# Macaron layer: routed expert half-steps before and after an attention stage

A Trainium2 kernel in raw Bass, and a series of changes to it. Each change is traced through the code, then its result is given.

The kernel keeps all of X in SBUF and walks it in blocks of 512 tokens: one feed-forward half-step over every block, an attention stage per batch, then a second half-step. Each step runs 18 units (2 shared, 16 routed). For each unit TensorE forms gate and up products, ScalarE applies Silu, VectorE multiplies into A or SU, VectorE or GpSimd applies a routed unit's weight from CB, and TensorE accumulates the down product in yP. Operands are split into high and low F32R parts, so each product is three matmuls. While one block is computed, the next is normalised, transposed through prepP and routed. Every engine runs its own program, and only counted semaphores order the engines against each other.

## The inputs

The reference program's inputs, by name, type and shape:

~~~text
L0_attn_x: float32 [4, 1024, 128]
L0_attn_Wqkv_w: float32 [384, 128]
L0_attn_Wqkv_b: float32 [384]
L0_attn_gn_w: float32 [128]
L0_attn_gn_b: float32 [128]
L0_attn_out_w: float32 [128, 128]
L0_attn_out_b: float32 [128]
L0_ffn_router_w: float32 [16, 128]
L0_ffn_bias: float32 [16]
L0_ffn_gate_w: float32 [16, 128, 128]
L0_ffn_up_w: float32 [16, 128, 128]
L0_ffn_down_w: float32 [16, 128, 128]
L0_ffn_sh_gate_w: float32 [128, 256]
L0_ffn_sh_up_w: float32 [128, 256]
L0_ffn_sh_down_w: float32 [256, 128]
~~~

## The kernel

This version passes the check below. Parts that the changes do not touch are left out, as marked.

~~~python
from contextlib import ExitStack
import concourse.bass as bass
from concourse import mybir
F32 = mybir.dt.float32
F32R = mybir.dt.float32r
U32 = mybir.dt.uint32
ALU = mybir.AluOpType
ACT = mybir.ActivationFunctionType
AX = mybir.AxisListType
P = 128
HEAD = 4
EPS = 1e-5
GROUPS, PER_GROUP = 4, 4
TOP_GROUPS, TOP_K = 2, 4
ROUTED_SCALE = 2.5
SHARED = 2
BLOCK = 512
TILES = BLOCK // P
NEAR_ZERO = 2.0 ** -24
def macaron_kernel(nc, x, Wqkv_w, Wqkv_b, gn_w, gn_b, out_w, out_b, router_w, bias,
                   gate_w, up_w, down_w, sh_gate_w, sh_up_w, sh_down_w, out):
    BATCH, SEQ, D = x.shape
    E = router_w.shape[0]
    UNITS = SHARED + E
    PAIR = 2 * UNITS
    BT = SEQ // P
    NBLK = BATCH * SEQ // BLOCK
    STEPS = 2 * NBLK
    PAIRS = STEPS // 2
    LAST = PAIRS - 1
    ATT0, ATT1 = 2, BATCH + 2
    LAG = 4
    SUS = 3
    SLOTS = 4
    POOL_WEIGHTED = (9, 11, 13, 15)
    ESEM = 4
    CSEM = 2
    AHEAD = 8
    ROUTE_OPS = 27
    IDENT_AT = 4
    CONSTS = 12
    ATT_OPS = 20
    assert D == P and BT * P == SEQ and NBLK == 2 * BATCH and E == GROUPS * PER_GROUP
    x_v = x.rearrange("b (p j) d -> b p j d", j=BT)
    out_v = out.rearrange("b (p h j) d -> b h p j d", h=2, j=TILES)
    ctx = ExitStack()
    with ctx:
        def sb(name, shape, dt=F32):
            return ctx.enter_context(nc.sbuf_tensor(name, shape, dt))
        def pb(name):
            return ctx.enter_context(nc.psum_tensor(name, [P, 512], F32))
        def sem(name):
            return ctx.enter_context(nc.semaphore(name))
        X = sb("X", [P, BATCH * BT, P])
        W_in = sb("W_in", [P, UNITS, 3, P])
        W_hi = sb("W_hi", [P, UNITS, 3, P], F32R)
        W_lo = sb("W_lo", [P, UNITS, 3, P], F32R)
        XT = sb("XT", [P, BLOCK])
        XT_hi = sb("XT_hi", [P, 2, BLOCK], F32R)
        XT_lo = sb("XT_lo", [P, 2, BLOCK], F32R)
        S = sb("S", [P, 2, BLOCK])
        SU = sb("SU", [P, SUS, BLOCK])
        A = sb("A", [P, SLOTS, BLOCK])
        A_hi = sb("A_hi", [P, SLOTS, BLOCK], F32R)
        A_lo = sb("A_lo", [P, SLOTS, BLOCK], F32R)
        CB = sb("CB", [P, E, BLOCK])
        YT = sb("YT", [P, BLOCK])
# ... lines 68 to 73 left out
        XN = sb("XN", [P, TILES, P])
# ... lines 75 to 90 left out
        picked = sb("picked", [P, TILES, E])
        masked = sb("masked", [P, TILES, E])
        top8 = sb("top8", [P, TILES, 8])
        idx8 = sb("idx8", [P, TILES, 8], U32)
        hot = sb("hot", [P, TILES, E, TOP_K])
        emask = sb("emask", [P, TILES, E])
        wsel = sb("wsel", [P, TILES, E])
        wsum = sb("wsum", [P, TILES])
        wrec = sb("wrec", [P, TILES])
        comb = sb("comb", [P, P])
        CT = sb("CT", [E * TILES, P])
        ones = sb("ones", [P, P])
        ident = sb("ident", [P, P])
        warm = sb("warm", [P, 1])
        half = sb("half", [P, BT])
        before = sb("before", [P, TILES, GROUPS, GROUPS])
        enum = sb("enum", [P, TILES, E, TOP_K])
        blk1 = sb("blk1", [P, P])
        blkm = sb("blkm", [P, P])
        R_in = sb("R_in", [E, P])
        RT = sb("RT", [P, E])
# ... lines 112 to 130 left out
        XA = sb("XA", [P, BT, P + 1])
        XAT = sb("XAT", [P, BT, P])
        GS = sb("GS", [P, P + 1])
        s_row = sb("s_row", [P, P])
        nmu = sb("nmu", [P, 1])
        P1 = sb("P1", [P, P])
        rv = sb("rv", [P, P])
        Gn = sb("Gn", [P, P])
# ... lines 139 to 141 left out
        AT = sb("AT", [P, P + 1])
# ... lines 143 to 148 left out
        gvar = sb("gvar", [P, 1])
        gmean = sb("gmean", [P, 1])
        grstd = sb("grstd", [P, 1])
        gsc1 = sb("gsc1", [P, 1])
        gms = sb("gms", [P, 1])
        gsh = sb("gsh", [P, 1])
        z1 = sb("z1", [P, 1])
        zb = sb("zb", [P, P])
        ATs = sb("ATs", [P, P])
        Bm = P1
        brow = Mf
        gateP = [pb("gateP0"), pb("gateP1")]
        upP = [pb("upP0"), pb("upP1")]
        yP = pb("yP")
        prepP = pb("prepP")
        backP = pb("backP")
        attP = pb("attP")
        combT = nc.dram_tensor("combT", [STEPS, E, BLOCK], F32, kind="Internal").ap()
        x_first, x_rest = sem("x_first"), sem("x_rest")
        w_in = [sem(f"w_in{i}") for i in range(1 + E // ESEM)]
        router_in, small_in = sem("router_in"), sem("small_in")
        const_seq = sem("const_seq")
        w_hi_done, w_lo_done = sem("w_hi_done"), sem("w_lo_done")
        setup_psum, setup_sb = sem("setup_psum"), sem("setup_sb")
        gate_done, up_done, down_done = sem("gate_done"), sem("up_done"), sem("down_done")
        silu_done, mul_done = sem("silu_done"), sem("mul_done")
        weighted, pool_weighted = sem("weighted"), sem("pool_weighted")
        high_done, low_done = sem("high_done"), sem("low_done")
        y_copied, y_back, x_updated = sem("y_copied"), sem("y_back"), sem("x_updated")
        stats_seq, rstd_ready, xn_ready = sem("stats_seq"), sem("rstd_ready"), sem("xn_ready")
        xt_done, xt_hi_ready, xt_lo_ready = sem("xt_done"), sem("xt_hi_ready"), sem("xt_lo_ready")
        xt_ready = sem("xt_ready")
        logits_done, silu_route, route_seq = sem("logits_done"), sem("silu_route"), sem("route_seq")
        norm_seq = sem("norm_seq")
        z_ready, row_added = sem("z_ready"), sem("row_added")
        ct_done, ct_ready, ct_stored = sem("ct_done"), sem("ct_ready"), sem("ct_stored")
        cb_in = [sem(f"cb_in{i}") for i in range(E // CSEM)]
        stored = sem("stored")
        att_seq = sem("att_seq")
        att_pow = sem("att_pow")
        att_pe = sem("att_pe")
        att_act = sem("att_act")
        xa_ready = sem("xa_ready")
        attended = sem("attended")
        block = ctx.enter_context(nc.Block())
        VE = E - len(POOL_WEIGHTED)
        POOLED = len(POOL_WEIGHTED)
        def weighted_by(step, w):
            if w in POOL_WEIGHTED:
                return pool_weighted, POOLED * step + POOL_WEIGHTED.index(w) + 1
            return weighted, VE * step + sum(v not in POOL_WEIGHTED for v in range(SHARED, w + 1))
        @block.sync
        def _(sp):
# ... lines 202 to 205 left out
            for i, w in enumerate((sh_gate_w, sh_up_w)):
                sp.dma_start(W_in[:, 0:SHARED, i, :],
                             w.rearrange("d (s f) -> d s f", s=SHARED)).then_inc(w_in[0], 16)
            sp.dma_start(W_in[:, 0:SHARED, 2, :],
                         sh_down_w.rearrange("(s f) d -> f s d", s=SHARED)).then_inc(w_in[0], 16)
            for g in range(E // ESEM):
                for i, w in enumerate((gate_w, up_w, down_w)):
# ... lines 213 to 219 left out
            for dst, src in ((Wq[:, 0:P], Wqkv_w[0:P]),
# ... lines 221 to 228 left out
                             (bob[:, :], out_b.unsqueeze(0).broadcast_to([P, P]))):
                sp.dma_start(dst, src).then_inc(small_in, 16)
            def spread_weights(t, first):
                sp.wait_ge(ct_ready, t + 1)
                sp.dma_start(combT[bass.ds(t, 1)].rearrange("o e (j p) -> (o e j) p", p=P),
                             CT[:, :]).then_inc(ct_stored, 16)
                sp.wait_ge(ct_stored, 16 * (t + 1))
                for g in range(E // CSEM):
                    if not first:
                        sp.wait_ge(high_done, UNITS * (t - 1) + SHARED + (g + 1) * CSEM)
                    src = combT[bass.ds(t, 1), g * CSEM:(g + 1) * CSEM, :]
                    sp.dma_start(CB[:, g * CSEM:(g + 1) * CSEM, :],
                                 src.broadcast_to([P, CSEM, BLOCK])).then_inc(cb_in[g], 16)
            def store(t):
                sp.wait_ge(x_updated, t + 1)
                blk = t - NBLK
                dst = out_v[bass.ds(blk // 2, 1), bass.ds(blk % 2, 1)]
                sp.dma_start(dst.rearrange("b h p j d -> (b h p) j d"),
                             X[:, bass.ds(blk * TILES, TILES), :]).then_inc(stored, 16)
            spread_weights(0, True)
# ... lines 249 to 256 left out
        def _(pool):
            def split_low(unit):
                pool.wait_ge(w_hi_done, unit + 1)
                pool.tensor_tensor(W_lo[:, unit, :, :], W_in[:, unit, :, :],
                                   W_hi[:, unit, :, :].bitcast(F32),
                                   ALU.subtract).then_inc(w_lo_done, 1)
            def split_activations(n, slot):
                pool.wait_ge(high_done, n + 1)
                pool.tensor_tensor(A_lo[:, slot, :], A[:, slot, :], A_hi[:, slot, :].bitcast(F32),
                                   ALU.subtract).then_inc(low_done, 1)
            def step_rstd(t):
                pool.wait_ge(stats_seq, 4 * (t + 1))
                pool.tensor_tensor(rstd[:, :], vareps[:, :], half[:, 0:TILES],
                                   ALU.pow).then_inc(rstd_ready, 1)
                pool.wait_ge(rstd_ready, 2 * t + 1)
                pool.tensor_tensor(shift[:, :], nmean[:, :], rstd[:, :], ALU.mult).then_inc(rstd_ready, 1)
            def next_low(t, q):
                pool.wait_ge(xt_hi_ready, t + 1)
                pool.tensor_tensor(XT_lo[:, q, :], XT[:, :], XT_hi[:, q, :].bitcast(F32),
                                   ALU.subtract).then_inc(xt_lo_ready, 1)
            pool.memset(ident[:, :], 0.0).then_inc(const_seq, 1)
            pool.memset(half[:, :], -0.5).then_inc(const_seq, 1)
            pool.memset(ones[:, :], 1.0).then_inc(const_seq, 1)
            pool.wait_ge(const_seq, 3)
            pool.affine_select(out=ident[:, :], in_=ident[:, :], compare_op=ALU.not_equal, fill=1.0,
                               base=0, pattern=[[-1, P]], channel_multiplier=1).then_inc(const_seq, 1)
            step_rstd(0)
# ... lines 284 to 298 left out
            pool.affine_select(out=heads, in_=heads, compare_op=ALU.is_ge, fill=0.0, base=HEAD - 1,
                               pattern=[[HEAD, P // HEAD], [0, HEAD]],
                               channel_multiplier=-1).then_inc(const_seq, 1)
            def pair(p, first, attention, last):
                n = PAIR * p
                for u in range(PAIR):
                    w, s = u % UNITS, u // UNITS
                    if first and u + AHEAD < UNITS:
                        split_low(u + AHEAD)
                    if w in POOL_WEIGHTED:
                        pool.wait_ge(mul_done, n + u + 1)
                        pool.wait_ge(low_done, n + u + 1 - SLOTS)
                        pool.wait_ge(cb_in[(w - SHARED) // CSEM], 16 * (2 * p + s + 1))
                        pool.tensor_tensor(A[:, u % SLOTS, :], SU[:, u % SUS, :], CB[:, w - SHARED, :],
                                           ALU.mult).then_inc(pool_weighted, 1)
                    if w == 1 and not (last and s == 1):
                        step_rstd(2 * p + s + 1)
                    if w == 7 and not (last and s == 1):
                        next_low(2 * p + s + 1, (s + 1) % 2)
                    if attention and u == 5:
                        pool.wait_ge(att_seq, ATT_OPS * (p - ATT0) + 4)
                        pool.tensor_tensor(arstd[:, :], avar[:, :], half[:, :],
                                           ALU.pow).then_inc(att_pow, 1)
                        pool.wait_ge(att_pow, 3 * (p - ATT0) + 1)
                        pool.tensor_tensor(ashift[:, :], anmean[:, :], arstd[:, :],
                                           ALU.mult).then_inc(att_pow, 1)
                    if attention and u == 30:
                        pool.wait_ge(att_seq, ATT_OPS * (p - ATT0) + 15)
                        pool.tensor_tensor(grstd[:, :], gvar[:, :], half[:, 0:1],
                                           ALU.pow).then_inc(att_pow, 1)
                    if not (first and u == 0):
                        split_activations(n + u - 1, (u - 1) % SLOTS)
# ... lines 331 to 340 left out
            pair(LAST, False, False, True)
            split_activations(PAIR * PAIRS - 1, (PAIR - 1) % SLOTS)
        @block.tensor
        def _(pe):
            def product(dst, hi_w, lo_w, hi_x, lo_x, start, stop):
                pe.matmul(dst, hi_w, hi_x, start=start, stop=False)
                pe.matmul(dst, lo_w, hi_x, start=False, stop=False)
                return pe.matmul(dst, hi_w, lo_x, start=False, stop=stop)
            def down(n, u, t):
                w = u % UNITS
                if w == 0 and not (isinstance(t, int) and t == 0):
                    pe.wait_ge(y_copied, t)
                pe.wait_ge(low_done, n + u + 1)
                product(yP[:, :], W_hi[:, w, 2, :], W_lo[:, w, 2, :], A_hi[:, u % SLOTS, :],
                        A_lo[:, u % SLOTS, :], w == 0, w == UNITS - 1).then_inc(down_done, 1)
            def transpose_back(t):
                pe.wait_ge(y_copied, t + 1)
                for j in range(TILES):
                    mm = pe.transpose(backP[:, j * P:(j + 1) * P], YT[:, j * P:(j + 1) * P], ident[:, :])
                mm.then_inc(y_back, 1)
            def transpose_next(t):
                pe.wait_ge(xn_ready, 2 * (t + 1))
                for j in range(TILES):
                    mm = pe.transpose(prepP[:, j * P:(j + 1) * P], XN[:, j, :], ident[:, :])
                mm.then_inc(xt_done, 1)
            def logits(t):
                pe.wait_ge(xt_ready, t + 1)
                for j in range(TILES):
                    mm = pe.matmul(prepP[:, j * E:(j + 1) * E], XT[:, j * P:(j + 1) * P], RT[:, :],
                                   start=True, stop=True)
                mm.then_inc(logits_done, 1)
            def transpose_weights(t):
                pe.wait_ge(route_seq, ROUTE_OPS * (t + 1))
                pe.transpose(prepP[:, 0:P], comb[:, :], ident[:, :]).then_inc(ct_done, 1)
            def attention_stage(u, b):
                v = ATT_OPS * b
                if u == 12:
                    pe.wait_ge(xa_ready, b + 1)
                    for j in range(BT):
                        mm = pe.matmul(attP[:, 0:P + 1], XA[:, j, 0:P], XA[:, j, :],
                                       start=(j == 0), stop=(j == BT - 1))
                    mm.then_inc(att_pe, 1)
                if u in (12, 15):
                    g = (u - 12) // 3
                    if g == 0:
                        pe.wait_ge(x_updated, 2 * (b + ATT0))
                    else:
                        pe.wait_ge(att_act, 6 * b + 2)
                    for j in range(TILES):
                        mm = pe.transpose(backP[:, j * P:(j + 1) * P], XA[:, g * TILES + j, 0:P], ident[:, :])
                    mm.then_inc(att_pe, 1)
                if u == 17:
                    pe.wait_ge(att_act, 6 * b + 1)
                    pe.wait_ge(att_seq, v + 5)
                    pe.matmul(attP[:, 0:P], GS[:, 0:P], WvT[:, :], start=True, stop=True)
                    pe.matmul(attP[:, P:2 * P], s_row[:, :], WvT[:, :], start=True, stop=True)
                    pe.matmul(attP[:, 2 * P:3 * P], s_row[:, :], ident[:, :],
                              start=True, stop=True).then_inc(att_pe, 1)
                if u == 19:
                    pe.wait_ge(att_seq, v + 8)
                    pe.matmul(attP[:, 0:P], WkT[:, :], P1[:, :], start=True, stop=True).then_inc(att_pe, 1)
                if u == 21:
                    pe.wait_ge(att_seq, v + 10)
                    pe.matmul(attP[:, 0:P + 1], Mm[:, :], Wq[:, :], start=True, stop=True)
                    pe.matmul(attP[:, 2 * P:3 * P], Wq[:, 0:P], Mm[:, :],
                              start=True, stop=True).then_inc(att_pe, 1)
                if u == 23:
                    pe.wait_ge(att_act, 6 * b + 5)
                    pe.matmul(attP[:, 0:P + 1], Am[:, :], Gc[:, :], start=True, stop=True).then_inc(att_pe, 1)
                if u == 26:
                    pe.wait_ge(att_seq, v + 12)
                    pe.matmul(attP[:, 2 * P:2 * P + 1], blkm[:, :], chmean[:, :],
                              start=True, stop=True).then_inc(att_pe, 1)
                if u == 28:
                    pe.wait_ge(att_seq, v + 14)
                    pe.matmul(attP[:, 3 * P:3 * P + 1], blkm[:, :], dev2[:, :],
                              start=True, stop=True).then_inc(att_pe, 1)
                if u == 32:
                    pe.wait_ge(att_seq, v + 19)
                    pe.matmul(attP[:, 0:P], ATs[:, :], WoT[:, :], start=True, stop=True)
                    pe.matmul(attP[:, P:2 * P], zb[:, :], WoT[:, :], start=True, stop=True).then_inc(att_pe, 1)
                if u == 34:
                    pe.wait_ge(att_act, 6 * b + 6)
                    pe.wait_ge(att_seq, v + 20)
                    pe.wait_ge(x_updated, 2 * (b + ATT0) + 1)
                    for g, bank in enumerate((attP, backP)):
                        for j in range(TILES):
                            mm = pe.matmul(bank[:, j * P:(j + 1) * P], XAT[:, g * TILES + j, :], Bm[:, :],
                                           start=True, stop=True)
                        mm.then_inc(att_pe, 1)
            def pair(p, first, attention, last, after=False):
                n, t0 = PAIR * p, 2 * p
                for u in range(PAIR + (LAG if last else 0)):
                    w, s = u % UNITS, u // UNITS
                    if u < PAIR:
                        if first and u < UNITS:
                            pe.wait_ge(w_lo_done, u + 1)
                        if w == 0:
                            pe.wait_ge(xt_lo_ready, t0 + s + 1)
                        for i, (dst, done, left) in enumerate(((gateP[u % 2], gate_done, silu_done),
                                                               (upP[u % 2], up_done, mul_done))):
                            if not (first and u < 2):
                                pe.wait_ge(left, n + u - 1)
                            product(dst[:, :], W_hi[:, w, i, :], W_lo[:, w, i, :], XT_hi[:, s, :],
                                    XT_lo[:, s, :], True, True).then_inc(done, 1)
                    if not (first and u < LAG):
                        down(n, u - LAG, t0 + (u - LAG) // UNITS)
                    if w == 6 and not (first and s == 0):
                        if attention and s == 1:
                            pe.wait_ge(att_act, 6 * (p - ATT0) + 3)
                        if s == 0 and after:
                            pe.wait_ge(attended, 2 * (p - ATT0 + 1))
                        transpose_back(t0 + s - 1)
                    if first and u == 1:
                        transpose_weights(0)
                    if not (last and s >= 1):
                        if w == 5:
                            transpose_next(t0 + s + 1)
                        if w == 7:
                            logits(t0 + s + 1)
                        if w == 16:
                            transpose_weights(t0 + s + 1)
                    if attention:
                        attention_stage(u, p - ATT0)
            pe.wait_ge(const_seq, IDENT_AT)
            pe.wait_ge(router_in, 32)
            pe.transpose(attP[:, 3 * P:3 * P + E], R_in[:, :], ident[0:E, 0:E]).then_inc(setup_psum, 1)
            transpose_next(0)
            pe.wait_ge(setup_sb, 1)
            logits(0)
            pe.wait_ge(small_in, 16 * 10)
            for i, w in enumerate((Wk_in, Wv_in, Wo_in)):
                mm = pe.transpose(attP[:, i * P:(i + 1) * P], w[:, :], ident[:, :])
            mm.then_inc(setup_psum, 1)
            pair(0, True, False, False)
            for p in range(1, ATT0):
# ... lines 477 to 484 left out
        def _(act):
            def split_high(unit):
                if unit == 0:
                    act.wait_ge(w_in[0], 48)
                if unit >= SHARED and (unit - SHARED) % ESEM == 0:
                    act.wait_ge(w_in[1 + (unit - SHARED) // ESEM], 48)
                act.copy(W_hi[:, unit, :, :], W_in[:, unit, :, :]).then_inc(w_hi_done, 1)
            def copy_y(t):
                act.wait_ge(down_done, UNITS * (t + 1))
                act.copy(YT[:, :], yP[:, :]).then_inc(y_copied, 1)
            def normalise(t, blk, half_of):
                act.wait_ge(rstd_ready, 2 * (t + 1))
                for j in range(2 * half_of, 2 * half_of + 2):
                    ins = act.activation(XN[:, j, :], X[:, bass.ds(blk * TILES + j, 1), :]
                                         .rearrange("p o d -> p (o d)"), ACT.Identity,
                                         scale=rstd[:, j:j + 1], bias=shift[:, j:j + 1])
                ins.then_inc(xn_ready, 1)
            def next_high(t, q):
                act.wait_ge(xt_ready, t + 1)
                act.copy(XT_hi[:, q, :], XT[:, :]).then_inc(xt_hi_ready, 1)
            def route_silu(t):
                act.wait_ge(route_seq, ROUTE_OPS * t + 3)
                act.activation(sil[:, :, :], lg[:, :, :], ACT.Silu).then_inc(silu_route, 1)
            def copy_weights(t):
                act.wait_ge(ct_done, t + 1)
                if not (isinstance(t, int) and t == 0):
                    act.wait_ge(ct_stored, 16 * t)
                act.copy(CT[:, :], prepP[0:E * TILES, 0:P]).then_inc(ct_ready, 1)
            def attention_stage(u, b):
                if 7 <= u < 11:
                    if u == 7:
                        act.wait_ge(att_pow, 3 * b + 2)
                    for j in range(2 * (u - 7), 2 * (u - 6)):
                        ins = act.activation(XA[:, j, 0:P], X[:, bass.ds(b * BT + j, 1), :]
                                             .rearrange("p o d -> p (o d)"), ACT.Identity,
                                             scale=arstd[:, j:j + 1], bias=ashift[:, j:j + 1])
                    if u == 10:
                        ins.then_inc(xa_ready, 1)
                if u == 13:
                    act.wait_ge(att_pe, 12 * b + 1)
                    act.copy(GS[:, :], attP[:, 0:P + 1]).then_inc(att_act, 1)
                if u in (13, 16):
                    g = (u - 13) // 3
                    act.wait_ge(att_pe, 12 * b + 2 + g)
                    act.copy(XAT[:, g * TILES:(g + 1) * TILES, :], backP[:, :]).then_inc(att_act, 1)
                if u == 22:
                    act.wait_ge(att_pe, 12 * b + 6)
                    act.copy(AT[:, :], attP[:, 0:P + 1]).then_inc(att_act, 1)
                    act.copy(Am[:, :], attP[:, 2 * P:3 * P]).then_inc(att_act, 1)
                if u == 33:
                    act.wait_ge(att_pe, 12 * b + 10)
                    act.copy(Bm[:, :], attP[:, 0:P]).then_inc(att_act, 1)
            def pair(p, first, attention, last):
                n, t0 = PAIR * p, 2 * p
                for u in range(PAIR + (LAG + 1 if last else 0)):
                    w, s = u % UNITS, u // UNITS
                    if w == LAG and not (first and s == 0):
                        copy_y(t0 + s - 1)
                    if u < PAIR:
                        act.wait_ge(gate_done, n + u + 1)
                        if not (first and u < 2):
                            act.wait_ge(mul_done, n + u - 1)
                        act.activation(S[:, u % 2, :], gateP[u % 2][:, :], ACT.Silu).then_inc(silu_done, 1)
                    if first and u == 1:
                        copy_weights(0)
                    if first and u + AHEAD < UNITS:
                        split_high(u + AHEAD)
                    if u <= PAIR and not (first and u == 0):
                        v = u - 1
                        if v % UNITS < SHARED:
                            act.wait_ge(mul_done, n + v + 1)
                        else:
                            act.wait_ge(*weighted_by(t0 + v // UNITS, v % UNITS))
                        if not (first and v < SLOTS):
                            act.wait_ge(down_done, n + v + 1 - SLOTS)
                        act.copy(A_hi[:, v % SLOTS, :], A[:, v % SLOTS, :]).then_inc(high_done, 1)
                    if not (last and s >= 1):
                        if w in (2, 3):
                            normalise(t0 + s + 1, 2 * ((p + s) % BATCH) + (1 - s), w - 2)
                        if w == 6:
                            next_high(t0 + s + 1, (s + 1) % 2)
                        if w == 9:
                            route_silu(t0 + s + 1)
                        if w == 17:
                            copy_weights(t0 + s + 1)
                    if attention:
                        attention_stage(u, p - ATT0)
            act.wait_ge(const_seq, 2)
            act.activation(warm[:, :], half[:, 0:1], ACT.Silu)
            normalise(0, 0, 0)
            normalise(0, 0, 1)
            next_high(0, 0)
            act.wait_ge(setup_psum, 1)
            act.copy(RT[:, :], attP[:, 3 * P:3 * P + E]).then_inc(setup_sb, 1)
            for unit in range(SHARED):
                split_high(unit)
            route_silu(0)
            for unit in range(SHARED, AHEAD):
                split_high(unit)
            act.wait_ge(setup_psum, 2)
            act.copy(WkT[:, :], attP[:, 0:P]).then_inc(setup_sb, 1)
            act.copy(WvT[:, :], attP[:, P:2 * P]).then_inc(setup_sb, 1)
            act.copy(WoT[:, :], attP[:, 2 * P:3 * P]).then_inc(setup_sb, 1)
            pair(0, True, False, False)
            for p in range(1, ATT0):
# ... lines 590 to 596 left out
        def _(dve):
            def merge_stats(seq, base, halves, nmean_out, var_out, tmp):
                dve.wait_ge(seq, base + 1)
                dve.tensor_tensor(tmp[:, 0, :], halves[:, :, 1], halves[:, :, 4], ALU.add)
                dve.tensor_tensor(tmp[:, 1, :], halves[:, :, 1], halves[:, :, 4], ALU.subtract)
                dve.tensor_tensor(tmp[:, 2, :], halves[:, :, 2], halves[:, :, 5], ALU.add).then_inc(seq, 1)
                dve.wait_ge(seq, base + 2)
                dve.tensor_scalar(nmean_out, tmp[:, 0, :], -0.5, None, ALU.mult)
                dve.scalar_tensor_tensor(tmp[:, 3, :], tmp[:, 1, :], 0.25, tmp[:, 1, :], ALU.mult, ALU.mult)
                dve.tensor_scalar(tmp[:, 4, :], tmp[:, 2, :], 1.0 / P, EPS, ALU.mult,
                                  ALU.add).then_inc(seq, 1)
                dve.wait_ge(seq, base + 3)
                dve.tensor_tensor(var_out, tmp[:, 3, :], tmp[:, 4, :], ALU.add).then_inc(seq, 1)
            def stats(t, blk):
                for j in range(TILES):
                    ins = dve.bn_stats(bst[:, j, :], X[:, bass.ds(blk * TILES + j, 1), :]
                                       .rearrange("p o d -> p (o d)"))
                ins.then_inc(stats_seq, 1)
                merge_stats(stats_seq, 4 * t, bst, nmean[:, :], vareps[:, :], parts)
            def next_full(t):
                dve.wait_ge(xt_done, t + 1)
                if not (isinstance(t, int) and t == 0):
                    dve.wait_ge(xt_lo_ready, t)
                dve.tensor_copy(XT[:, :], prepP[:, :]).then_inc(xt_ready, 1)
            G16 = TILES * GROUPS
            comb_v = comb[:, 0:E * TILES].rearrange("p (e j) -> p j e", j=TILES)
            def route(t, part):
                base = ROUTE_OPS * t
                sel4 = sel[:, :, :].rearrange("p t (g i) -> p (t g) i", i=PER_GROUP)
                if part == 0:
                    dve.wait_ge(logits_done, t + 1)
                    flat = prepP[:, 0:TILES * E]
                    near_f = near[:, :, :].rearrange("p t e -> p (t e)")
                    dve.tensor_scalar(near_f, flat, -NEAR_ZERO, None, ALU.is_gt).then_inc(route_seq, 1)
                    dve.wait_ge(route_seq, base + 1)
# ... lines 632 to 699 left out
                if part == 7:
                    dve.wait_ge(route_seq, base + 24)
                    dve.tensor_reduce(emask[:, :, :], hot[:, :, :, :], AX.X, ALU.add).then_inc(route_seq, 1)
                    dve.wait_ge(route_seq, base + 25)
                    dve.tensor_tensor(wsel[:, :, :], emask[:, :, :], score[:, :, :],
                                      ALU.mult).then_inc(route_seq, 1)
                    dve.wait_ge(route_seq, base + 26)
                    dve.tensor_reduce(wsum[:, :], wsel[:, :, :], AX.X, ALU.add).then_inc(norm_seq, 1)
                    dve.wait_ge(norm_seq, 3 * t + 1)
                    dve.tensor_scalar(wsum[:, :], wsum[:, :], 1e-20, None, ALU.add).then_inc(norm_seq, 1)
                    dve.wait_ge(norm_seq, 3 * t + 2)
                    dve.reciprocal(wrec[:, :], wsum[:, :]).then_inc(norm_seq, 1)
                    dve.wait_ge(norm_seq, 3 * t + 3)
                    rec = wrec[:, :].unsqueeze(2).broadcast_to([P, TILES, E])
                    dve.scalar_tensor_tensor(comb_v, wsel[:, :, :], ROUTED_SCALE, rec,
                                             ALU.mult, ALU.mult).then_inc(route_seq, 1)
            def residual(t, blk):
                dve.wait_ge(y_back, t + 1)
                xb = X[:, bass.ds(blk * TILES, TILES), :].rearrange("p j d -> p (j d)")
                dve.scalar_tensor_tensor(xb, backP[:, :], 0.5, xb, ALU.mult,
                                         ALU.add).then_inc(x_updated, 1)
            def attention_stage(u, b):
                v = ATT_OPS * b
                if 1 <= u <= 4:
# ... lines 724 to 761 left out
                    dve.wait_ge(att_seq, v + 12)
                    dve.tensor_reduce(chvar[:, :], quad[:, :], AX.X, ALU.add)
                    dve.wait_ge(att_pe, 12 * b + 8)
                    dve.tensor_copy(gmean[:, :], attP[:, 2 * P:2 * P + 1])
                    dve.tensor_tensor(dev[:, :], chmean[:, :], attP[:, 2 * P:2 * P + 1],
                                      ALU.subtract).then_inc(att_seq, 1)
                    dve.wait_ge(att_seq, v + 13)
                    dve.scalar_tensor_tensor(dev2[:, :], dev[:, :], dev[:, :], chvar[:, :],
                                             ALU.mult, ALU.add).then_inc(att_seq, 1)
                if u == 29:
                    dve.wait_ge(att_pe, 12 * b + 9)
                    dve.tensor_scalar(gvar[:, :], attP[:, 3 * P:3 * P + 1], EPS, None,
                                      ALU.add).then_inc(att_seq, 1)
                if u == 31:
                    dve.wait_ge(att_pow, 3 * b + 3)
                    dve.tensor_tensor(gsc1[:, :], grstd[:, :], gw[:, :], ALU.mult).then_inc(att_seq, 1)
                    dve.wait_ge(att_seq, v + 16)
                    dve.tensor_tensor(gms[:, :], gmean[:, :], gsc1[:, :], ALU.mult)
                    dve.tensor_scalar(ATs[:, :], AT[:, 0:P], gsc1[:, :], None, ALU.mult).then_inc(att_seq, 1)
# ... lines 781 to 797 left out
                if u == 35:
                    for g, bank in enumerate((attP, backP)):
# ... lines 800 to 802 left out
                        dve.tensor_tensor(xb, bank[:, :], xb, ALU.add).then_inc(attended, 1)
            def weight(p, u, first):
                n, w, s = PAIR * p, u % UNITS, u // UNITS
                if w < SHARED or w in POOL_WEIGHTED:
                    return
                e = w - SHARED
                dve.wait_ge(mul_done, n + u + 1)
                if e % CSEM == 0 or w - 1 in POOL_WEIGHTED:
                    dve.wait_ge(cb_in[e // CSEM], 16 * (2 * p + s + 1))
                if not (first and u < SLOTS):
                    dve.wait_ge(low_done, n + u + 1 - SLOTS)
                dve.tensor_tensor(A[:, u % SLOTS, :], SU[:, u % SUS, :], CB[:, e, :],
                                  ALU.mult).then_inc(weighted, 1)
            def pair(p, first, attention, last):
                n, t0 = PAIR * p, 2 * p
                for u in range(PAIR):
                    w, s = u % UNITS, u // UNITS
                    if w in (13, 14) and not (last and s == 1):
                        dve.wait_ge(route_seq, ROUTE_OPS * (t0 + s + 1) + (21 if w == 13 else 22))
                    if not (first and u == 0):
                        weight(p, u - 1, first)
                    dve.wait_ge(silu_done, n + u + 1)
                    dve.wait_ge(up_done, n + u + 1)
                    if w < SHARED:
                        if not (first and u < SLOTS):
                            dve.wait_ge(low_done, n + u + 1 - SLOTS)
                        dst = A[:, u % SLOTS, :]
                    else:
                        if (w - SUS) in POOL_WEIGHTED:
                            dve.wait_ge(*weighted_by(t0 + s, w - SUS))
                        dst = SU[:, u % SUS, :]
                    dve.tensor_tensor(dst, upP[u % 2][:, :], S[:, u % 2, :], ALU.mult).then_inc(mul_done, 1)
                    if w == 7 and not (first and s == 0):
                        residual(t0 + s - 1, 2 * ((p - 1 + s) % BATCH) + (1 - s))
                    if not (last and s == 1):
                        t, blk = t0 + s + 1, 2 * ((p + s) % BATCH) + (1 - s)
                        if w == 0:
                            if first and s == 0:
                                dve.wait_ge(x_rest, 16 * BATCH)
                            if not first:
                                dve.wait_ge(mul_done, n)
                            stats(t, blk)
                        if w == 6:
                            next_full(t)
                        if 8 <= w < 16:
                            route(t, w - 8)
                    if attention:
                        attention_stage(u, p - ATT0)
            dve.memset(comb[:, :], 0.0)
            dve.wait_ge(x_first, 16)
            stats(0, 0)
            next_full(0)
            dve.wait_ge(router_in, 32)
            dve.wait_ge(const_seq, CONSTS)
            dve.tensor_scalar(blkm[:, :], blk1[:, :], 1.0 / HEAD, None, ALU.mult).then_inc(attended, 2)
            for part in range(8):
                if part in (5, 6):
                    dve.wait_ge(route_seq, 21 if part == 5 else 22)
                route(0, part)
            pair(0, True, False, False)
# ... lines 863 to 868 left out
            pair(LAST, False, False, True)
            weight(LAST, PAIR - 1, False)
            residual(STEPS - 1, NBLK - 1)
_INS = ["L0_attn_x", "L0_attn_Wqkv_w", "L0_attn_Wqkv_b", "L0_attn_gn_w", "L0_attn_gn_b",
        "L0_attn_out_w", "L0_attn_out_b", "L0_ffn_router_w", "L0_ffn_bias", "L0_ffn_gate_w",
        "L0_ffn_up_w", "L0_ffn_down_w", "L0_ffn_sh_gate_w", "L0_ffn_sh_up_w", "L0_ffn_sh_down_w"]
_OUTS = [((4, 1024, 128), "float32")]
def kernel(**inputs):
# ... lines 877 to 882 left out
    for name in _INS:
        a = _np.ascontiguousarray(inputs[name])
        arrays[f"in_{name}_dram"] = a
        args.append(nc.dram_tensor(f"in_{name}_dram", a.shape, _mybir.dt.from_np(a.dtype), kind="ExternalInput").ap())
    for i, (shape, dtype) in enumerate(_OUTS):
        dt = _mybir.dt.from_np(_np.dtype(dtype))
        args.append(nc.dram_tensor(f"out_{i}_dram", shape, dt, kind="ExternalOutput").ap())
# ... lines 890 to 894 left out
~~~

## The check

Each version is built for the chip and then run in the instruction-level simulator with its race detector on. The run must end, and the outputs must be finite and agree with the reference within bounds. A version can fail by a data race (a PSUM bank conflict among them), a semaphore race, a deadlock, NaN or inf, wrong values, a read of memory that it has not written, or a refusal by the build. The simulator fills memory that was never written with NaN and refuses most reads of bytes that still belong to an earlier tile.

## Change 1, to the kernel above

~~~diff
--- before.py
+++ after.py
@@ -271,6 +271,7 @@
                 pool.wait_ge(rstd_ready, 2 * t + 1)
                 pool.tensor_tensor(shift[:, :], nmean[:, :], rstd[:, :], ALU.mult).then_inc(rstd_ready, 1)
             def next_low(t, q):
+                pool.wait_ge(xt_ready, t + 1)
                 pool.wait_ge(xt_hi_ready, t + 1)
                 pool.tensor_tensor(XT_lo[:, q, :], XT[:, :], XT_hi[:, q, :].bitcast(F32),
                                    ALU.subtract).then_inc(xt_lo_ready, 1)
@@ -500,8 +501,8 @@
                                          scale=rstd[:, j:j + 1], bias=shift[:, j:j + 1])
                 ins.then_inc(xn_ready, 1)
             def next_high(t, q):
-                act.wait_ge(xt_ready, t + 1)
-                act.copy(XT_hi[:, q, :], XT[:, :]).then_inc(xt_hi_ready, 1)
+                act.wait_ge(xt_done, t + 1)
+                act.copy(XT_hi[:, q, :], prepP[:, :]).then_inc(xt_hi_ready, 1)
             def route_silu(t):
                 act.wait_ge(route_seq, ROUTE_OPS * t + 3)
                 act.activation(sil[:, :, :], lg[:, :, :], ACT.Silu).then_inc(silu_route, 1)
~~~

The change makes next_high copy prepP into XT_hi after xt_done instead of copying XT after xt_ready, and gives next_low its own wait on xt_ready. Two things are to be checked: whether next_high has finished reading prepP before logits of the same step writes it, and whether next_low reads XT only after next_full has filled it for that step.

`logits` writes `prepP` after `pe.wait_ge(xt_ready, t + 1)`, and `xt_ready` is raised by `dve.tensor_copy(XT[:, :], prepP[:, :])` in `next_full`. The ScalarE copy in `next_high` raises `xt_hi_ready`, for which `logits` has no wait. So `logits` itself does not order its write behind the ScalarE read, which is one fault. For `next_low`, `pool.wait_ge(xt_ready, t + 1)` names the increment that `next_full` makes once per step after filling `XT`, so that place holds.

Another pair meets earlier. `pb` makes `prepP` `[P, 512]` in F32, 2048 bytes per partition, which is one bank. In step 0 `transpose_next(0)` raises `xt_done` to 1, and this one increment releases both `dve.wait_ge(xt_done, t + 1)` and `act.wait_ge(xt_done, t + 1)`. VectorE and ScalarE then read all 128 partitions of that bank with no wait between them.

The Trainium skill (PSUM — Partial Sum Buffer) counts two reads by different engines in one bank and quadrant as a collision that corrupts data. It precedes the `logits` write, because `logits(0)` needs the `xt_ready` that the VectorE read raises and the `setup_sb` that ScalarE raises after its own read.

Verdict: it fails with a data race.

Result: the version failed with a data race.

~~~text
PsumBankConflict: PSUM bank conflict (core 0): Activation READ(prepP) and the earlier DVE READ(prepP) both use PSUM bank 5, partitions 0-31, and nothing orders them: the earlier instruction is DVE instruction #13 and engine Activation is only synchronized with DVE instructions through #12. Two engines may not access one 2048-byte PSUM bank within the same 32-partition quadrant at the same time, reads included and whether or not their bytes overlap (here partitions 0-127 on DVE and 0-127 on Activation): the bank is one single-ported RAM per partition and the hardware does not arbitrate. On trn2 the NEFF runs to completion and NRT reports TRAINIUM_NC_ERROR_TYPE_PSUM_COLLISION (NRT_EXEC_COMPLETED_WITH_ERR, code 1004), a colliding read can return corrupted data and a colliding Activation or DVE write is mostly dropped; measured for every pairing of a PE write, an Activation read or write and a DVE read or write in one block, clean across quadrants and across banks. Order the two with a semaphore wait, or put them on different banks. (neuron-cc's scheduler fences such pairs, in a pass concourse does not run; Tile serializes the accesses to each PSUM bank.)
[cut]
~~~

## Change 2, to the kernel above

~~~diff
--- before.py
+++ after.py
@@ -97,7 +97,7 @@
         wsel = sb("wsel", [P, TILES, E])
         wsum = sb("wsum", [P, TILES])
         wrec = sb("wrec", [P, TILES])
-        comb = sb("comb", [P, P])
+        comb = sb("comb", [P, E, TILES])
         CT = sb("CT", [E * TILES, P])
         ones = sb("ones", [P, P])
         ident = sb("ident", [P, P])
@@ -155,7 +155,7 @@
         z1 = sb("z1", [P, 1])
         zb = sb("zb", [P, P])
         ATs = sb("ATs", [P, P])
-        Bm = P1
+        Bm = sb("Bm", [P, P])
         brow = Mf
         gateP = [pb("gateP0"), pb("gateP1")]
         upP = [pb("upP0"), pb("upP1")]
@@ -271,6 +271,7 @@
                 pool.wait_ge(rstd_ready, 2 * t + 1)
                 pool.tensor_tensor(shift[:, :], nmean[:, :], rstd[:, :], ALU.mult).then_inc(rstd_ready, 1)
             def next_low(t, q):
+                pool.wait_ge(xt_ready, t + 1)
                 pool.wait_ge(xt_hi_ready, t + 1)
                 pool.tensor_tensor(XT_lo[:, q, :], XT[:, :], XT_hi[:, q, :].bitcast(F32),
                                    ALU.subtract).then_inc(xt_lo_ready, 1)
@@ -364,6 +365,7 @@
                     mm = pe.transpose(prepP[:, j * P:(j + 1) * P], XN[:, j, :], ident[:, :])
                 mm.then_inc(xt_done, 1)
             def logits(t):
+                pe.wait_ge(xt_hi_ready, t + 1)
                 pe.wait_ge(xt_ready, t + 1)
                 for j in range(TILES):
                     mm = pe.matmul(prepP[:, j * E:(j + 1) * E], XT[:, j * P:(j + 1) * P], RT[:, :],
@@ -371,7 +373,8 @@
                 mm.then_inc(logits_done, 1)
             def transpose_weights(t):
                 pe.wait_ge(route_seq, ROUTE_OPS * (t + 1))
-                pe.transpose(prepP[:, 0:P], comb[:, :], ident[:, :]).then_inc(ct_done, 1)
+                pe.transpose(prepP[0:E * TILES, 0:P], comb[:, :, :].rearrange("p e j -> p (e j)"),
+                             ident[:, :]).then_inc(ct_done, 1)
             def attention_stage(u, b):
                 v = ATT_OPS * b
                 if u == 12:
@@ -500,8 +503,8 @@
                                          scale=rstd[:, j:j + 1], bias=shift[:, j:j + 1])
                 ins.then_inc(xn_ready, 1)
             def next_high(t, q):
-                act.wait_ge(xt_ready, t + 1)
-                act.copy(XT_hi[:, q, :], XT[:, :]).then_inc(xt_hi_ready, 1)
+                act.wait_ge(xt_done, t + 1)
+                act.copy(XT_hi[:, q, :], prepP[:, :]).then_inc(xt_hi_ready, 1)
             def route_silu(t):
                 act.wait_ge(route_seq, ROUTE_OPS * t + 3)
                 act.activation(sil[:, :, :], lg[:, :, :], ACT.Silu).then_inc(silu_route, 1)
@@ -619,7 +622,6 @@
                     dve.wait_ge(xt_lo_ready, t)
                 dve.tensor_copy(XT[:, :], prepP[:, :]).then_inc(xt_ready, 1)
             G16 = TILES * GROUPS
-            comb_v = comb[:, 0:E * TILES].rearrange("p (e j) -> p j e", j=TILES)
             def route(t, part):
                 base = ROUTE_OPS * t
                 sel4 = sel[:, :, :].rearrange("p t (g i) -> p (t g) i", i=PER_GROUP)
@@ -711,7 +713,7 @@
                     dve.reciprocal(wrec[:, :], wsum[:, :]).then_inc(norm_seq, 1)
                     dve.wait_ge(norm_seq, 3 * t + 3)
                     rec = wrec[:, :].unsqueeze(2).broadcast_to([P, TILES, E])
-                    dve.scalar_tensor_tensor(comb_v, wsel[:, :, :], ROUTED_SCALE, rec,
+                    dve.scalar_tensor_tensor(comb[:, :, :].rearrange("p e j -> p j e"), wsel[:, :, :], ROUTED_SCALE, rec,
                                              ALU.mult, ALU.mult).then_inc(route_seq, 1)
             def residual(t, blk):
                 dve.wait_ge(y_back, t + 1)
@@ -848,7 +850,6 @@
                             route(t, w - 8)
                     if attention:
                         attention_stage(u, p - ATT0)
-            dve.memset(comb[:, :], 0.0)
             dve.wait_ge(x_first, 16)
             stats(0, 0)
             next_full(0)
~~~

The change shapes comb as [P, E, TILES] without its memset, gives Bm its own buffer, has next_high read prepP, and adds waits in next_low and logits. Two things are to be checked: whether next_high and next_full both finish reading prepP before logits overwrites it, and whether transpose_weights finds every element of comb written and puts it in the row that CT expects.

`logits` now waits for `xt_hi_ready` and `xt_ready`, both at `t + 1`. The ScalarE copy in `next_high` raises the first, and the VectorE copy in `next_full` raises the second, each on completion. Both reads of `prepP` end before `logits` overwrites it.

`comb` holds 16 × 4 = 64 elements per partition, and the product over `[P, TILES, E]` writes all 64, so none depends on the memset. `"p e j -> p (e j)"` puts expert `e`, tile `j` in row `e * 4 + j` of `prepP[0:E * TILES, 0:P]`, the order of `(o e j) p` in the store of `CT`.

The two reads still have to be ordered against each other. `prepP` is 512 F32 values, 2048 bytes per partition, one bank. In step 0 `transpose_next(0)` raises `xt_done` to 1, which releases `dve.wait_ge(xt_done, t + 1)` and `act.wait_ge(xt_done, t + 1)` together. Neither engine awaits the other before reading 128 partitions of that bank. The Trainium skill (PSUM — Partial Sum Buffer) states that such accesses collide, reads against reads included, and return wrong data.

Verdict: it fails with a data race.

Result: the version failed with a data race.

~~~text
PsumBankConflict: PSUM bank conflict (core 0): Activation READ(prepP) and the earlier DVE READ(prepP) both use PSUM bank 5, partitions 0-31, and nothing orders them: the earlier instruction is DVE instruction #12 and engine Activation is only synchronized with DVE instructions through #11. Two engines may not access one 2048-byte PSUM bank within the same 32-partition quadrant at the same time, reads included and whether or not their bytes overlap (here partitions 0-127 on DVE and 0-127 on Activation): the bank is one single-ported RAM per partition and the hardware does not arbitrate. On trn2 the NEFF runs to completion and NRT reports TRAINIUM_NC_ERROR_TYPE_PSUM_COLLISION (NRT_EXEC_COMPLETED_WITH_ERR, code 1004), a colliding read can return corrupted data and a colliding Activation or DVE write is mostly dropped; measured for every pairing of a PE write, an Activation read or write and a DVE read or write in one block, clean across quadrants and across banks. Order the two with a semaphore wait, or put them on different banks. (neuron-cc's scheduler fences such pairs, in a pass concourse does not run; Tile serializes the accesses to each PSUM bank.)
[cut]
~~~

## Change 3, to the kernel above

~~~diff
--- before.py
+++ after.py
@@ -768,7 +768,7 @@
                     dve.wait_ge(att_seq, v + 13)
                     dve.scalar_tensor_tensor(dev2[:, :], dev[:, :], dev[:, :], chvar[:, :],
                                              ALU.mult, ALU.add).then_inc(att_seq, 1)
-                if u == 29:
+                if u == 30:
                     dve.wait_ge(att_pe, 12 * b + 9)
                     dve.tensor_scalar(gvar[:, :], attP[:, 3 * P:3 * P + 1], EPS, None,
                                       ALU.add).then_inc(att_seq, 1)
@@ -813,25 +813,32 @@
                     dve.wait_ge(low_done, n + u + 1 - SLOTS)
                 dve.tensor_tensor(A[:, u % SLOTS, :], SU[:, u % SUS, :], CB[:, e, :],
                                   ALU.mult).then_inc(weighted, 1)
+            def multiply(p, u, first):
+                n, w, s = PAIR * p, u % UNITS, u // UNITS
+                dve.wait_ge(silu_done, n + u + 1)
+                dve.wait_ge(up_done, n + u + 1)
+                if w < SHARED:
+                    if not (first and u < SLOTS):
+                        dve.wait_ge(low_done, n + u + 1 - SLOTS)
+                    dst = A[:, u % SLOTS, :]
+                else:
+                    if (w - SUS) in POOL_WEIGHTED:
+                        dve.wait_ge(*weighted_by(2 * p + s, w - SUS))
+                    dst = SU[:, u % SUS, :]
+                dve.tensor_tensor(dst, upP[u % 2][:, :], S[:, u % 2, :], ALU.mult).then_inc(mul_done, 1)
             def pair(p, first, attention, last):
                 n, t0 = PAIR * p, 2 * p
                 for u in range(PAIR):
                     w, s = u % UNITS, u // UNITS
                     if w in (13, 14) and not (last and s == 1):
                         dve.wait_ge(route_seq, ROUTE_OPS * (t0 + s + 1) + (21 if w == 13 else 22))
+                    late = first and u == SHARED + 1
+                    if not (first and u == 0) and not late:
+                        weight(p, u - 1, first)
                     if not (first and u == 0):
+                        multiply(p, u, first)
+                    if late:
                         weight(p, u - 1, first)
-                    dve.wait_ge(silu_done, n + u + 1)
-                    dve.wait_ge(up_done, n + u + 1)
-                    if w < SHARED:
-                        if not (first and u < SLOTS):
-                            dve.wait_ge(low_done, n + u + 1 - SLOTS)
-                        dst = A[:, u % SLOTS, :]
-                    else:
-                        if (w - SUS) in POOL_WEIGHTED:
-                            dve.wait_ge(*weighted_by(t0 + s, w - SUS))
-                        dst = SU[:, u % SUS, :]
-                    dve.tensor_tensor(dst, upP[u % 2][:, :], S[:, u % 2, :], ALU.mult).then_inc(mul_done, 1)
                     if w == 7 and not (first and s == 0):
                         residual(t0 + s - 1, 2 * ((p - 1 + s) % BATCH) + (1 - s))
                     if not (last and s == 1):
~~~

The change moves the gvar operation to u == 30, factors the product of upP and S into multiply, and puts one early weight call after multiply. Two things are to be checked: whether every unit of each pair has its product written and mul_done raised once, and whether att_seq reaches the count that pool awaits before grstd without a wait cycle.

`multiply(p, u, first)` is the only line that writes a product and raises `mul_done`, and it stands under `if not (first and u == 0)`. In the first pair `u` of 0 is skipped, so the program holds 35 of the pair's 36 products, and unit 0's `A[:, 0, :]` gets none. At `u` of 1 VectorE multiplies unit 1 into `A[:, 1, :]` and raises `mul_done` to 1. ScalarE at `u` of 1 has `v` of 0 and waits `act.wait_ge(mul_done, n + v + 1)`, which is 1. Unit 1's increment satisfies it, and the copy into `A_hi[:, 0, :]` reads a slot that nothing has written.

The short count would also stop VectorE: `weight` for unit 3 at `u` of 4 awaits `mul_done` of 4 with only 3 raised. ScalarE's read at `u` of 1 comes first.

For `gvar`, VectorE at `u` of 30 needs `att_pe` of 9, raised by TensorE at `u` of 28. It then raises `att_seq` to 15, which GpSimd awaits at `u` of 30. VectorE awaits `grstd` only at 31, so this place closes no circle.

Verdict: it reads memory that it has not written, or goes out of bounds.

Result: the version read memory that it had not written, or went out of bounds.

~~~text
RuntimeError: Attempt to read data for sbuf tensor A (id: 15) accessed memory that's uninitialized
~~~
